# A change to a kernel

A Trainium2 kernel in raw Bass. Each change is traced through the code before it is run; then its result is given, and at the end why.

## The inputs

The reference program's inputs, by name, type and shape:

~~~text
L0_attn_x: float32 [4, 1024, 128]
L0_attn_w_q: float32 [128, 1024]
L0_attn_w_k: float32 [128, 1024]
L0_attn_w_v: float32 [128, 1024]
L0_attn_w_proj: float32 [1024, 128]
L0_attn_b_proj: float32 [128]
L0_attn_ln_gamma: float32 [128]
L0_attn_ln_beta: float32 [128]
L0_ffn_gate_w: float32 [32, 128]
L0_ffn_gate_bias: float32 [32]
L0_ffn_w_gate: float32 [32, 64, 128]
L0_ffn_w_up: float32 [32, 64, 128]
L0_ffn_w_down: float32 [32, 128, 64]
L0_ffn_sh_gate: float32 [128, 128]
L0_ffn_sh_up: float32 [128, 128]
L0_ffn_sh_down: float32 [128, 128]
L1_attn_W_qkv: float32 [128, 384]
L1_attn_b_qkv: float32 [384]
L1_attn_W_out: float32 [128, 128]
L1_attn_b_out: float32 [128]
L1_ffn_Wg: float32 [128, 8]
L1_ffn_bg: float32 [8]
L1_ffn_W1: float32 [8, 128, 512]
L1_ffn_b1: float32 [8, 512]
L1_ffn_W2: float32 [8, 512, 128]
L1_ffn_b2: float32 [8, 128]
L1_ffn_gamma: float32 [128]
L1_ffn_beta: float32 [128]
L2_attn_A_real: float32 [128]
L2_attn_A_imag: float32 [128]
L2_attn_B_real: float32 [128]
L2_attn_B_imag: float32 [128]
L2_attn_C_real: float32 [128]
L2_attn_C_imag: float32 [128]
L2_attn_D: float32 [128]
L2_ffn_w_router: float32 [128, 8]
L2_ffn_b_router: float32 [8]
L2_ffn_w1: float32 [8, 128, 512]
L2_ffn_b1: float32 [8, 512]
L2_ffn_w2: float32 [8, 512, 128]
L2_ffn_b2: float32 [8, 128]
L3_attn_Wq: float32 [128, 256]
L3_attn_bq: float32 [256]
L3_attn_Wk: float32 [128, 256]
L3_attn_bk: float32 [256]
L3_attn_Wv: float32 [128, 256]
L3_attn_bv: float32 [256]
L3_attn_Wg: float32 [128, 256]
L3_attn_bg: float32 [256]
L3_attn_Wo: float32 [256, 128]
L3_attn_bo: float32 [128]
L3_ffn_index_b: int32 [256]
L3_ffn_index_t: int32 [256]
L3_ffn_sw1: float32 [64, 128]
L3_ffn_sb1: float32 [64]
L3_ffn_sw2: float32 [64, 128]
L3_ffn_sb2: float32 [64]
L3_ffn_sw3: float32 [128, 64]
L3_ffn_sb3: float32 [128]
L3_ffn_s_ln_g: float32 [64]
L3_ffn_s_ln_b: float32 [64]
L3_ffn_sg_w: float32 [1, 128]
L3_ffn_sg_b: float32 [1]
L3_ffn_eg_w: float32 [8, 128]
L3_ffn_eg_b: float32 [8]
L3_ffn_exp_bias: float32 [8]
L3_ffn_ew1: float32 [8, 64, 128]
L3_ffn_eb1: float32 [8, 64]
L3_ffn_ew2: float32 [8, 64, 128]
L3_ffn_eb2: float32 [8, 64]
L3_ffn_ew3: float32 [8, 128, 64]
L3_ffn_eb3: float32 [8, 128]
L3_ffn_sel_ln_g: float32 [64]
L3_ffn_sel_ln_b: float32 [64]
~~~

## The kernel

This version passes the check below. Parts that the changes do not touch are left out, as marked.

~~~python
import concourse.bass as bass
from concourse import mybir
from contextlib import ExitStack
F32 = mybir.dt.float32
F16 = mybir.dt.float16
BF16 = mybir.dt.bfloat16
I32 = mybir.dt.int32
U32 = mybir.dt.uint32
ALU = mybir.AluOpType
ACT = mybir.ActivationFunctionType
AX = mybir.AxisListType
P = 128
D = 128
BATCH, SEQ = 4, 1024
TOK = BATCH * SEQ
NT = TOK // P
CH = 512
NCH = TOK // CH
TPC = CH // P
# ... lines 20 to 23 left out
class Stage:
# ... lines 25 to 33 left out
    def sb(self, name, shape, dt=F32):
        return self.stack.enter_context(self.nc.sbuf_tensor(f"{self.name}_{name}", shape, dt))
    def ps(self, name, shape, dt=F32):
        return self.stack.enter_context(self.nc.psum_tensor(f"{self.name}_{name}", shape, dt))
    def sem(self, name):
        self.sems.append(self.nc.alloc_semaphore(f"{self.name}_{name}"))
        return self.sems[-1]
# ... lines 41 to 44 left out
        self.eng, self.sem, self.n = eng, sem, 0
    def __call__(self, ins, base=0):
# ... lines 47 to 56 left out
        block = st.block()
        @block.gpsimd
        def _(pool):
            nc.gpsimd.memset(ident[:], 0.0).then_inc(cleared, 1)
            pool.wait_ge(cleared, 1)
            nc.gpsimd.affine_select(out=ident[:], in_=ident[:], compare_op=ALU.not_equal, fill=1.0, base=0,
                                    pattern=[[-1, P]], channel_multiplier=1).then_inc(made, 1)
            pool.wait_ge(made, 1)
# ... lines 65 to 82 left out
        self.dve, self.link = dve, Chain(dve, self.step)
    def statistics(self, g):
        V, c = self.nc.vector, self.own(g)
# ... lines 86 to 94 left out
        V, c = self.nc.vector, self.own(g)
        self.dve.wait_ge(self.std_ready, g + 1)
        self.link(V.reciprocal(self.rstd[:, c], self.std[:, c]))
        V.scalar_tensor_tensor(out=self.shift[:, c].unsqueeze(2), in0=self.moments[:, c, 0:1], scalar=-1.0, in1=self.rstd[:, c].unsqueeze(2),
                               op0=ALU.mult, op1=ALU.mult).then_inc(self.scale_ready, 1)
    def normalise_first(self):
        V = self.nc.vector
# ... lines 102 to 125 left out
def wide_attention_stage(nc, xnT, normed_by, w_q, w_k, w_v, o_d, sums_d, inv_d, max_d, w_d):
# ... lines 127 to 129 left out
    KT = SEQ // P
# ... lines 131 to 138 left out
    X_SCALE, W_SCALE = 2.0 ** 4, 2.0 ** 6
    MADE = 1.0 / (X_SCALE * W_SCALE)
    SCALE = {"q": HD ** -0.5 * MADE, "k": MADE, "v": MADE}
    PARTS = ((0, 0), (0, 1), (1, 0))
    PIECES = (("k", 0), ("k", 1), ("q", 0), ("q", 1), ("v", 0), ("v", 1))
# ... lines 144 to 153 left out
    with Stage(nc, "attn0") as st:
# ... lines 155 to 160 left out
        shift, sel = st.sb("shift", [P, 2, SEQ], BF16), st.sb("sel", [P, P], BF16)
# ... lines 162 to 164 left out
        sums, flat, invB = st.sb("sums", [P, CH]), st.sb("flat", [P, NC * heads * CH // P]), st.sb("invB", [P, NC, CH])
# ... lines 166 to 182 left out
        block = st.block()
        INS = 4
        rows_of = lambda h: slice(h * HD, (h + 1) * HD)
        def iterations(eng, body):
            body(0, 0, True, False)
            with eng.Fori(0, (NI - 2) // 2) as j:
                body(2 * j + 1, 1, False, False)
                body(2 * j + 2, 0, False, False)
            body(NI - 1, 1, False, True)
# ... lines 192 to 236 left out
            def body(i, slot, first, final):
                if not final:
                    sp.wait_ge(made, len(PIECES) * (i + 1))
                    load_in(i + 2, slot, w_d)
                lower(i, slot, 1)
                if not first:
                    factors(i - 1, 1 - slot)
                if not final:
                    lower(i + 1, 1 - slot, 0)
                if not first:
                    store(i - 1, 1 - slot)
# ... lines 248 to 301 left out
        def _(pe):
# ... lines 303 to 323 left out
            def look(i, slot, m, first):
                t, half = divmod(m, 2)
# ... lines 326 to 345 left out
            def project(i, slot, n, first=False):
                what, half = PIECES[n]
# ... lines 348 to 435 left out
        def _(act):
# ... lines 437 to 442 left out
            def take(i, slot, n, first=False):
                what, half = PIECES[n]
# ... lines 445 to 478 left out
            def high(n):
                src, parts, scale = inputs()[n]
                if n < 1 or n > 3:
                    act.wait_ge(norm.evacuated, max(n - 3, 0) + 1)
                nc.scalar.activation(parts[0], src, ACT.Copy, scale=scale).then_inc(all_hi, 1)
# ... lines 484 to 511 left out
        def _(dve):
            V = nc.vector
            def maximum(i, m, first=False):
                t, half = divmod(m, 2)
                dve.wait_ge(peeked, U * i + m + 1)
                V.tensor_reduce(half_max[:, :, t, half], first_look(m) if first else peek[:], AX.X, ALU.max, negate=True).then_inc(maxed, 1)
# ... lines 518 to 527 left out
            def take_low(i, slot, n, first=False):
                what, half = PIECES[n]
                dve.wait_ge(hi_ready, 4 * i + n + 1)
                own = (slice(None), slot, WHICH[what], slice(half * CH, (half + 1) * CH))
                V.scalar_tensor_tensor(out=lo[own], in0=first_piece(n) if first else small[:], scalar=SCALE[what], in1=hi[own],
                                       op0=ALU.mult, op1=ALU.subtract).then_inc(lo_ready, 1)
# ... lines 534 to 562 left out
            def low(n):
                src, parts, scale = inputs()[n]
# ... lines 565 to 592 left out
def narrow_attention_stage(nc, ident, q_d, k_d, v_d, o_d, l_d, max_d, beside):
    HEADS, R = 16, 8
    HG = 4
    PAIR = 2
    NP = HG // PAIR
# ... lines 598 to 603 left out
    KT = SEQ // P
# ... lines 605 to 612 left out
    HALF_ITEMS = U // NQ
# ... lines 614 to 619 left out
    with Stage(nc, "attn1") as st:
# ... lines 621 to 632 left out
        stored = [st.sem(f"stored{half}") for half in range(NQ)]
        peeked, maxed, merged, max_ready, scored, exped, weighed, read_out = (
            st.sem(n) for n in ("peeked", "maxed", "merged", "max_ready", "scored", "exped", "weighed", "read_out"))
        block = st.block()
# ... lines 637 to 642 left out
        def iterations(eng, body):
            body(0, 0, True, False)
            with eng.Fori(0, LOOPS) as j:
                body(2 * j + 1, 1, False, False)
                body(2 * j + 2, 0, False, False)
            body(NI - 1, 1, False, True)
        @block.sync
        def _(sp):
            def load(i, slot, first=False):
                b, g = i // NG, i % NG
                for dst, src, order in ((qe, q_d, Q_PARTS), (ke, k_d, K_PARTS)):
                    if first and dst is ke:
                        sp.wait_ge(ones_made, 2 * PAIR)
                    for blk, part in enumerate(order):
                        parts = src[part][bass.ds(g * HG * R, HG * R), bass.ds(b * SEQ, SEQ)].rearrange("(m n r) t -> n r m t", n=PAIR, r=R)
                        for n in range(PAIR):
                            sp.dma_start(dst[n * ROWS + blk * R:n * ROWS + (blk + 1) * R, slot, :, :], parts[n]).then_inc(loaded[slot], DMA)
# ... lines 660 to 675 left out
            def store(i, half):
                b, g = i // NG, i % NG
                sp.wait_ge(read_out, NQ * i + half + 1)
                for first, count, dst in ((0, R, o_d), (R, 1, l_d)):
                    for h in range(HG):
                        sp.dma_start(dst.rearrange("(g h r) t -> h g r t", h=HG, r=count)[
                                         h, bass.ds(g, 1), :, bass.ds(b * SEQ + half * CH, CH)].rearrange("a r t -> (a r) t"),
                                     out[h * COL + first:h * COL + first + count, half, :]).then_inc(stored[half], DMA)
            def body(i, slot, first, final, aside):
                if not final:
                    if not first:
                        sp.wait_ge(scored, U * i)
                    load(i + 1, 1 - slot)
                    if not first:
                        sp.wait_ge(weighed, U * i)
                    load_v(i + 1, 1 - slot)
                shift(i, slot, 1)
                if not first:
                    store(i - 1, 1)
                aside()
                store(i, 0)
                if not final:
                    shift(i + 1, 1 - slot, 0)
# ... lines 699 to 711 left out
            for half in range(NQ):
                sp.wait_ge(stored[half], 1 + DMA * STORES * NI)
        @block.gpsimd
        def _(pool):
            nc.gpsimd.memset(v[:], 1.0).then_inc(cleared, 1)
            for c in range(NQ):
                nc.gpsimd.memset(nmax[:, c, :], 0.0).then_inc(cleared, 1)
            for half in range(NQ):
                nc.gpsimd.memset(out[:, half, 0:1], 0.0).then_inc(stored[half], 1)
            def hold(n):
                pool.wait_ge(scored, U * (n // SENDS) + LEAD + n % SENDS * (U - LEAD) // SENDS)
            job.run(pool, nc, hold)
        @block.tensor
        def _(pe):
            mm = nc.tensor.matmul
            def look(i, slot, m, first):
                c, pair, t, half = m // HALF_ITEMS, m // KT % NP, m // HALF_ITEMS * TPC + m % KT // 2, m % 2
# ... lines 729 to 763 left out
            def body(i, slot, first, final):
                for k in range(U):
                    scores(i, slot, k, first)
                    n, n_slot, m = item_beside(i, slot, k)
                    if not (final and n_slot != slot):
                        look(n, n_slot, m, False)
                    if k >= BEHIND:
                        weigh(i, slot, k - BEHIND, first)
                    elif not first:
                        weigh(i - 1, 1 - slot, k - BEHIND + U, False)
# ... lines 774 to 779 left out
        def _(act):
            def read(i, half):
                act.wait_ge(weighed, U * i + (half + 1) * KT * NP)
                act.wait_ge(stored[half], 1 + DMA * STORES * i)
                nc.scalar.activation(out[:, half, :], acc[:], ACT.Copy).then_inc(read_out, 1)
            def body(i, slot, first, final):
                for k in range(U):
                    act.wait_ge(scored, U * i + k + 1)
                    if k % NP == 0 and not (first and PAIR * k < NPROB):
                        act.wait_ge(weighed, U * i + k + NP - NP * NPROB // HG)
                    for n in range(PAIR * k, PAIR * (k + 1)):
                        nc.scalar.activation(prob[:, n % NPROB, :], score[:, n % RING, :], ACT.Exp).then_inc(exped, 1)
                    if k == BEHIND - 1 and not first:
                        read(i - 1, 1)
                    elif k == U // 2 + BEHIND - 1:
                        read(i, 0)
# ... lines 796 to 799 left out
        def _(dve):
            V = nc.vector
            def maximum(i, m):
                c, pair, t, half = m // HALF_ITEMS, m // KT % NP, m // HALF_ITEMS * TPC + m % KT // 2, m % 2
# ... lines 804 to 815 left out
            def body(i, slot, first, final):
                for k in range(U):
                    n, n_slot, m = item_beside(i, slot, k)
                    if final and n_slot != slot:
                        return
                    maximum(n, m)
                    if m == U - 1:
                        merge(n, 1, not first)
                    elif m == HALF_ITEMS - 1:
                        merge(n, 0, True)
# ... lines 826 to 837 left out
def output_projection(nc, name, o_d, sums_d, scale, w, bias, residual, s, beside=None):
    KH = o_d.shape[0] // P
    with Stage(nc, name) as st:
# ... lines 841 to 843 left out
        sums = st.sb("sums", [P, 2, KH, CH]) if sums_d is not None else None
# ... lines 845 to 850 left out
        block = st.block()
        def iterations(eng, body):
            body(0, 0, True)
            body(1, 1, True)
            with eng.Fori(1, NCH // 2) as j:
                body(2 * j, 0, False)
                body(2 * j + 1, 1, False)
        @block.gpsimd
        def _(pool):
            if job:
                job.run(pool, nc)
        @block.sync
        def _(sp):
            if job:
                job.load(sp)
            sp.dma_start(wt[:], w.rearrange("(k p) d -> p k d", p=P)).then_inc(consts, DMA)
            sp.dma_start(bias_b[:], broadcast_rows(bias)).then_inc(consts, DMA)
            def load(i, slot, first):
                if not first:
                    sp.wait_ge(projected, i - 1)
                sp.dma_start(o[:, slot, :, :], o_d.rearrange("(k p) t -> p k t", p=P)[:, :, bass.ds(i * CH, CH)]
                             ).then_inc(o_loaded[slot], DMA)
                if sums_d is not None:
                    sp.dma_start(sums[:, slot, :, :], sums_d.rearrange("(k p) t -> p k t", p=P)[:, :, bass.ds(i * CH, CH)]
                                 ).then_inc(o_loaded[slot], DMA)
            iterations(sp, load)
        @block.tensor
        def _(pe):
            pe.wait_ge(consts, 2 * DMA)
            def body(i, slot, first):
                if sums_d is not None:
                    pe.wait_ge(divided, i + 2)
                else:
                    pe.wait_ge(o_loaded[slot], DMA * ((i - slot) // 2 + 1))
                if not first:
                    pe.wait_ge(summed, i - 1)
                for t in range(TPC):
                    for h in range(KH):
                        last = nc.tensor.matmul(acc[:, slot, t, :], o[:, slot, h, t * P:(t + 1) * P], wt[:, h, :],
                                                start=(h == 0), stop=(h == KH - 1))
                last.then_inc(projected, 1)
            iterations(pe, body)
        @block.vector
        def _(dve):
# ... lines 895 to 902 left out
            def body(i, slot, first):
                if sums_d is not None:
                    divide(i, slot)
                dve.wait_ge(projected, i + 1)
                if residual and not first:
                    dve.wait_ge(summed, i - 1)
                own = s[:, bass.ds(i * TPC, TPC), :]
                ins = nc.vector.tensor_tensor(y[:, slot, :, :] if residual else own, acc[:, slot, :, :],
                                              bias_b[:].unsqueeze(1).to_broadcast([P, TPC, D]), ALU.add)
                if residual:
                    ins.then_inc(biased, 1)
                    dve.wait_ge(biased, i + 1)
                    ins = nc.vector.tensor_tensor(own, own, y[:, slot, :, :], ALU.add)
                ins.then_inc(summed, 1)
            iterations(dve, body)
# ... lines 918 to 924 stand in the diff
        y = st.sb("y", [P, 2, TPC, D])
# ... lines 926 to 933 stand in the diff
        before = st.sb("before", [P, 8, 8])
        rank = st.sb("rank", [P, NT, 8])
        red = st.sb("red", [P, NT])
        cT = gated.cT
# ... lines 938 to 944 stand in the diff
        names = ("router_in", "made", "w_turned", "w_ready", "logits", "route_step", "scored", "parts_ready", "b_turned", "b_copied")
        (router_in, made, w_turned, w_ready, logits, route_step, scored, parts_ready, b_turned, b_copied) = (st.sem(n) for n in names)
        gated_in = st.sem("gated_in")
        block = st.block()
        @block.sync
        def _(sp):
            sp.dma_start(wr[:], router).then_inc(router_in, DMA)
            sp.dma_start(router_b[:], broadcast_rows(router_bias)).then_inc(router_in, DMA)
            job.load(sp)
            sp.wait_ge(router_in, 2 * DMA)
            sp.dma_start(wt[:], w.rearrange("(k p) d -> p k d", p=P)).then_inc(consts, DMA)
            sp.dma_start(bias_b[:], broadcast_rows(bias)).then_inc(consts, DMA)
            for i in range(NCH):
                if i >= 2:
                    sp.wait_ge(projected, i - 1)
                sp.dma_start(o[:, i % 2, :, :], o_d.rearrange("(k p) t -> p k t", p=P)[:, :, i * CH:(i + 1) * CH]
                             ).then_inc(o_loaded[i % 2], DMA)
            gated.load(sp, gated_in)
            job.store(sp)
            sp.wait_ge(gated_in, gated.LOADS * DMA)
        @block.gpsimd
        def _(pool):
            nc.gpsimd.memset(before[:], 1.0).then_inc(made, 1)
            nc.gpsimd.tensor_copy(ident16[:], ident[:]).then_inc(made, 1)
            pool.wait_ge(made, 2)
            nc.gpsimd.affine_select(out=before[:], in_=before[:], compare_op=ALU.is_ge, fill=0.0, base=-1,
                                    pattern=[[1, 8], [-1, 8]], channel_multiplier=0).then_inc(made, 1)
            job.square(pool, nc)
            gated.select(pool, made, 3)
        @block.tensor
        def _(pe):
# ... lines 976 to 979 left out
                last = nc.tensor.matmul(lg[:, t, :], xnT[:, t * P:(t + 1) * P], wT[:], start=True, stop=True)
            last.then_inc(logits, 1)
            pe.wait_ge(consts, 2 * DMA)
            def turn_weights():
                pe.wait_ge(made, 3)
                pe.wait_ge(parts_ready, 1)
# ... lines 986 to 992 stand in the diff
                if i == NCH - 1:
                    turn_weights()
                pe.wait_ge(o_loaded[i % 2], DMA * (i // 2 + 1))
                if i >= 2:
                    pe.wait_ge(summed, i - 1)
                for t in range(TPC):
# ... lines 999 to 1003 left out
        def _(act):
            job.root(act, nc)
            act.wait_ge(logits, 1)
            nc.scalar.activation(score[:], lg[:], ACT.Sigmoid).then_inc(scored, 1)
        @block.vector
        def _(dve):
# ... lines 1010 to 1024 left out
            def group_scores():
                dve.wait_ge(made, 3)
                dve.wait_ge(scored, 1)
                link(V.tensor_tensor(tmp[:], score[:], router_b[:].unsqueeze(1).to_broadcast(full), ALU.add))
                member = lambda j: tmp[:].rearrange("p t (g m) -> p (t g) m", m=4)[:, :, j]
# ... lines 1030 to 1044 left out
            def rank_groups():
# ... lines 1046 to 1050 left out
                link(V.tensor_tensor(tmp[:].rearrange("p t (g m) -> p (t g) m", m=4), tmp[:].rearrange("p t (g m) -> p (t g) m", m=4),
                                     over(rank[:].rearrange("p t g -> p (t g)").unsqueeze(2), [P, NT * 8, 4]), ALU.mult))
            def find_best():
                for t in range(NT):
                    last = V.max(best[:, t, :], tmp[:, t, :])
                link(last)
            def mark_best():
                for t in range(NT):
                    last = V.match_replace(pick[:, t, :], best[:, t, :], tmp[:, t, :], TAKEN)
                link(last)
            def weights():
                link(V.tensor_scalar(pick[:], pick[:], TAKEN / 2, None, ALU.is_lt))
                link(V.tensor_tensor(pick[:], pick[:], score[:], ALU.mult))
                link(V.reduce_sum(red[:], pick[:], AX.X))
                link(V.tensor_scalar(red[:], red[:], 1e-20, None, ALU.add))
                link(V.reciprocal(red[:], red[:]))
# ... lines 1067 to 1077 stand in the diff
            for k in range(3):
                job.double(dve, k)
            dve.wait_ge(consts, 2 * DMA)
            group_scores()
            compare_groups()
            take(0)
            rank_groups()
# ... lines 1085 to 1096 left out
            for n in range(NT // 8):
                dve.wait_ge(b_turned, n + 1)
                V.tensor_copy(cT[:, n * 8 * P:(n + 1) * 8 * P].rearrange("r (t p) -> r t p", p=P), trb[:, n % 2, :, :]).then_inc(b_copied, 1)
# ... lines 1100 to 1105 left out
def combine_stage(nc, name, ident, x, s, s_norm, f_d, f_turned, f_norm, x_out, xn_d, xnT):
# ... lines 1107 to 1110 left out
    picks = not f_turned and f_d.shape[0] == 2 * TOK
    last_stage = x_out is not None
    with Stage(nc, name) as st:
# ... lines 1114 to 1125 left out
        summed, gated, x_ready = (st.sem(n) for n in ("summed", "gated", "x_ready"))
        turned, evacuated, stored = (st.sem(n) for n in ("turned", "evacuated", "stored"))
        block = st.block()
# ... lines 1129 to 1131 left out
        def _(sp):
            for g in range(NG):
                for j, dst in enumerate((f, f2) if picks else () if f_turned else (f,)):
                    sp.dma_start(dst[:, grp(g), :], rows(f_d[j * TOK:(j + 1) * TOK, :])[:, grp(g), :]).then_inc(loaded[g], DMA)
# ... lines 1136 to 1148 left out
        def _(dve):
# ... lines 1150 to 1181 left out
            def combine(g):
                dve.wait_ge(gated, g + 1)
# ... lines 1184 to 1221 left out
        def _(pe):
            def turn_f(g):
                if g >= 2:
                    pe.wait_ge(gated, g - 1)
# ... lines 1226 to 1242 left out
        def _(act):
# ... lines 1244 to 1251 left out
            def silu(g):
# ... lines 1253 to 1262 left out
                nc.scalar.activation(gate[:, g % 2, :, :], ftp[:, g % 2, :, :] if f_turned else f[:, grp(g), :], ACT.Silu).then_inc(gated, 1)
# ... lines 1264 to 1284 left out
                    silu(g + 1)
                if not last_stage:
                    if g:
                        evacuate(g - 1)
                    norm_x(g)
            if not last_stage:
                evacuate(NG - 1)
# ... lines 1292 to 1309 stand in the diff
                self.nc.gpsimd.affine_select(out=own, in_=own, compare_op=ALU.is_ge, fill=0.0, base=base,
                                             pattern=[[sign, self.NSEL * P]], channel_multiplier=-sign * width).then_inc(made, 1)
                n += 1
    def load(self, sp, loaded):
        w_gate, w_up, w_down, sh_gate, sh_up, sh_down = self.weights
        for n, (src, sh) in enumerate(((w_gate, sh_gate), (w_up, sh_up), (w_down, sh_down))):
            own = self.raw[:, n, 0:self.HT - 1, :]
# ... lines 1317 to 1320 left out
            sp.dma_start(self.raw[:, n, self.HT - 1, :], sh).then_inc(loaded, DMA)
def gated_experts_stage(nc, ident, xnT, gated, fT):
    E = 32
    HT = 17
    NSEL = gated.NSEL
    X_SCALE, W_SCALE, H_SCALE = 2.0 ** 4, 2.0 ** 7, 2.0 ** 6
    UP = X_SCALE * W_SCALE
    PARTS = ((0, 0), (0, 1), (1, 0))
    PIECE = 256
    NX, AHEAD, EACH = TOK // PIECE, 2 * CH // PIECE, 6
    raw, cT, sel = gated.raw, gated.cT, gated.sel
    assert AHEAD + 2 * EACH == NX and 2 * EACH < HT
    with Stage(nc, "experts0") as st:
        x_parts = [st.sb(f"x{n}", [P, TOK], F16) for n in range(2)]
# ... lines 1335 to 1345 stand in the diff
        first_up, second_up, w_turned, w_high, w_split, x_high, x_split = (
            st.sem(n) for n in ("first_up", "second_up", "w_turned", "w_high", "w_split", "x_high", "x_split"))
        block = st.block()
        def iterations(eng, body):
            body(0, 0, True)
            body(1, 1, False)
            with eng.Fori(1, NCH // 2) as j:
                body(2 * j, 0, False)
                body(2 * j + 1, 1, False)
        def turned(n):
            return up[n % 4 // 2][:, n % 2, :]
        def piece(n):
            return (slice(None), slice(n * PIECE, (n + 1) * PIECE))
        def piece_at(i, k):
            return AHEAD + i * EACH + k // 2 - 1 if isinstance(i, int) and k % 2 == 0 and 2 <= k <= 2 * EACH else None
        def before(i, k, back):
            return (i, k - back, 0) if k >= back else (i - 1, k - back + HT, 1)
        st.sems.append(gated.stored)
# ... lines 1364 to 1369 stand in the diff
            for m in range(3):
                for t in range(HT):
                    if t % 4 == 0 and n >= 4:
                        pe.wait_ge(w_split, n - 3)
                    last = nc.tensor.transpose(turned(n)[:, t % 4 * P:(t % 4 + 1) * P], raw[:, m, t, :], ident[:])
                    if t % 4 == 3 or t == HT - 1:
# ... lines 1376 to 1379 left out
            def product(out, ws, cols, xs, own, start, stop):
                for n, (pw, px) in enumerate(PARTS):
                    ins = nc.tensor.matmul(out, ws[pw][:, cols], xs[px][own], start=start and n == 0, stop=stop and n == 2)
                return ins
            def down(i, slot, k):
                pe.wait_ge(h_split, i * HT + k + 1)
                if k == 0 and not (isinstance(i, int) and i == 0):
# ... lines 1387 to 1392 stand in the diff
                    pe.wait_ge(x_split, NX)
                for k in range(HT):
# ... lines 1395 to 1409 stand in the diff
            iterations(pe, body)
            for k in (HT - 2, HT - 1):
                down(NCH - 1, 1, k)
        @block.scalar
        def _(act):
            def split_high(b):
                nc.scalar.activation(x_parts[0][piece(b)], xnT[piece(b)], ACT.Copy, scale=X_SCALE).then_inc(x_high, 1)
# ... lines 1417 to 1419 left out
            for dst in (up_w[0][0], up_w[1][0], down_w[0]):
                for t in range(0, HT, 4):
                    width = min(4, HT - t) * P
# ... lines 1423 to 1426 left out
            def high(i, slot, k, any_before):
                s = (slot * HT + k) % 2
                act.wait_ge(mixed, i * HT + k + 1)
                if any_before:
                    act.wait_ge(summed, i * HT + k - 1)
                nc.scalar.activation(h_parts[0][:, s, :], h[:, s, :], ACT.Copy).then_inc(h_high, 1)
            def copy_out(i):
                act.wait_ge(summed, (i + 1) * HT)
                nc.scalar.activation(fT[:, bass.ds(i * CH, CH)], acc[:], ACT.Copy, scale=1.0 / (H_SCALE * W_SCALE)).then_inc(copied, 1)
            def body(i, slot, first):
                for k in range(HT):
                    s = (slot * HT + k) % 2
                    n = i * HT + k
                    act.wait_ge(first_up, n + 1)
                    if not (first and k < 2):
                        act.wait_ge(mixed, n - 1)
                    nc.scalar.activation(a[:, s, :], up[0][:, s, :], ACT.Silu, scale=1.0 / UP).then_inc(acted, 1)
                    if piece_at(i, k) is not None:
                        split_high(piece_at(i, k))
                    if not (first and k == 0):
                        c, m, other = before(i, k, 1)
                        high(c, slot ^ other, m, not (first and k < 3))
                    if k == 2 and not first:
                        copy_out(i - 1)
            iterations(act, body)
            high(NCH - 1, 1, HT - 1, True)
            copy_out(NCH - 1)
        @block.vector
        def _(dve):
            V = nc.vector
            def split_low(b):
                dve.wait_ge(x_high, b + 1)
                V.scalar_tensor_tensor(out=x_parts[1][piece(b)], in0=xnT[piece(b)], scalar=X_SCALE, in1=x_parts[0][piece(b)],
                                       op0=ALU.mult, op1=ALU.subtract).then_inc(x_split, 1)
# ... lines 1461 to 1463 left out
            for high, low in (*up_w, down_w):
                for t in range(0, HT, 4):
                    own = (slice(None), slice(t * P, min(t + 4, HT) * P))
                    dve.wait_ge(w_high, n + 1)
                    V.scalar_tensor_tensor(out=low[own], in0=turned(n)[:, 0:min(4, HT - t) * P], scalar=W_SCALE, in1=high[own],
                                           op0=ALU.mult, op1=ALU.subtract).then_inc(w_split, 1)
                    n += 1
            def low_part(i, slot, k):
                s = (slot * HT + k) % 2
                dve.wait_ge(h_high, i * HT + k + 1)
                V.scalar_tensor_tensor(out=h_parts[1][:, s, :], in0=h[:, s, :], scalar=1.0, in1=h_parts[0][:, s, :],
                                       op0=ALU.mult, op1=ALU.subtract).then_inc(h_split, 1)
            def body(i, slot, first):
                for k in range(HT):
                    s = (slot * HT + k) % 2
                    n = i * HT + k
                    dve.wait_ge(acted, n + 1)
                    dve.wait_ge(second_up, n + 1)
                    if not (first and k < 2):
                        dve.wait_ge(h_split, n - 1)
# ... lines 1484 to 1490 stand in the diff
                        low_part(c, slot ^ other, m)
                    if piece_at(i, k) is not None:
                        split_low(piece_at(i, k))
            iterations(dve, body)
            low_part(NCH - 1, 1, HT - 1)
class ExpertWeights:
    LOADS = 1
    def __init__(self, ctx, nc, name, weights_d):
        self.weights_d = weights_d
        E, _, F = weights_d[0].shape
        self.w2 = ctx.enter_context(nc.sbuf_tensor(f"{name}_w2", [P, E * F], F32))
# ... lines 1502 to 1504 left out
    def load_one(self, sp, e, loaded):
        w2_d = self.weights_d[2]
        F = w2_d.shape[1]
        sp.dma_start(self.w2[:, bass.ds(e * F, F)].rearrange("p (k d) -> p k d", d=D),
                     w2_d[bass.ds(e, 1)].rearrange("a (k p) d -> p (a k) d", p=P)).then_inc(loaded, DMA)
class RowScatter:
    def __init__(self, st, held, send_d, share_d, xs_d, weights, blank_d=None):
# ... lines 1512 to 1527 left out
    def clear(self, sp, n):
        sp.dma_start(self.blank_d[bass.ds(n * P * BLANK, P * BLANK), :].rearrange("(p r) d -> p (r d)", p=P), self.blank[:]
# ... lines 1530 to 1554 left out
class DividedProjection:
# ... lines 1556 to 1561 left out
        self.o, self.inv, self.sums = st.sb("attn_o", [P, TOK]), st.sb("attn_inv", [P, NCH, CH]), st.sb("attn_sums", [P, CH])
# ... lines 1563 to 1575 left out
    def spread(self, sp):
        sp.wait_ge(self.inverted, 1)
        sp.dma_start(self.pieces(self.inv_d), self.sums[:]).then_inc(self.inv_out, DMA)
        sp.wait_ge(self.inv_out, DMA)
        for i in range(NCH):
            sp.dma_start(self.inv[:, i, :], self.inv_d[:, i * CH:(i + 1) * CH].unsqueeze(1).to_broadcast([self.heads, P // self.heads, CH])
                         ).then_inc(self.inv_in[i], DMA)
    def invert(self, dve):
        V = self.nc.vector
# ... lines 1585 to 1591 left out
        own = slice(i * CH, (i + 1) * CH)
# ... lines 1593 to 1604 left out
        own = self.tiles(r)
        self.nc.vector.tensor_tensor(self.s[:, own[0]:own[-1] + 1, :], bank[:].rearrange("p (t d) -> p t d", d=D),
                                     self.bias_b[:].unsqueeze(1).to_broadcast([P, len(own), D]), ALU.add).then_inc(self.summed, 1)
def sorted_experts_stage(nc, name, ident, blocks, xs_d, expert_d, weights, y_d, beside=None):
    E = 8
    F = 4 * D
# ... lines 1611 to 1614 left out
    with Stage(nc, name) as st:
# ... lines 1616 to 1626 left out
        up = st.ps("up", [P, 2, F])
# ... lines 1628 to 1633 left out
        block = st.block()
        NCONST = 3
        def iterations(eng, body, between=None):
            for u in range(UNROLL):
                body(u, u, True, False)
            START = 3 if between else 1
            for n in range(1, START):
                for u in range(UNROLL):
                    body(UNROLL * n + u, u, False, False)
            if between:
                between()
            with eng.Fori(START, NL - 1) as j:
                for u in range(UNROLL):
                    body(UNROLL * j + u, u, False, False)
            for u in range(UNROLL):
                body(blocks - UNROLL + u, u, False, True)
# ... lines 1650 to 1652 left out
        def _(sp):
# ... lines 1654 to 1658 left out
            def load_x(n, u):
                sp.wait_ge(x_turned, n - UNROLL + 1)
                sp.wait_ge(kept, n - UNROLL + 1)
                sp.dma_start(x[:, u, :], xs_d[bass.ds(n * P, P), :]).then_inc(loaded[u], DMA)
            def load_w1(n, u, first=False):
# ... lines 1664 to 1666 left out
                sp.dma_start(w1[:, u, :], w1_d[bass.ds(e, 1)].rearrange("a d f -> d (a f)")).then_inc(w1_in[u], DMA)
# ... lines 1668 to 1727 left out
            def body(n, u, first, final):
                s = u % 2
                if not (final and u >= UNROLL - 2):
                    turn_x(n + 2, (u + 2) % UNROLL, True)
                if not (final and u == UNROLL - 1):
                    project(n + 1, (u + 1) % UNROLL, not (first and u == 0))
                if not (first and u == 0):
                    down(n - 1, 1 - s, not (first and u < 3))
# ... lines 1736 to 1748 left out
        def _(act):
# ... lines 1750 to 1754 left out
            def body(n, u, first, final):
                s = u % 2
                e = expert_of(act, n)
                act.wait_ge(projected, n + 1)
                if not (first and u < 2):
                    act.wait_ge(summed, n - 1)
                for k in range(FT):
                    own = slice(k * P, (k + 1) * P)
                    nc.scalar.activation(hidT[:, s, own], up[:, s, own], ACT.Gelu, bias=b1[:, bass.ds(e * FT + k, 1)]).then_inc(gelu_done, 1)
                if not (final and u >= UNROLL - 2):
                    copy_x(n + 2, s, True)
# ... lines 1766 to 1770 left out
        def _(dve):
            V = nc.vector
            def finish(n, s):
# ... lines 1774 to 1776 left out
                V.tensor_scalar(b2_share[:, s, :], b2[:, bass.ds(e * D, D)], share, None, ALU.mult).then_inc(b2_ready, 1)
# ... lines 1778 to 1781 left out
            def body(n, u, first, final):
                s = u % 2
                if not (first and u == 0):
                    finish(n - 1, 1 - s)
# ... lines 1786 to 1804 left out
def dispatch_and_project_stage(nc, xnT, w, bias, blocks, xs_d, send_d, weight_d, expert_d, w_qkv, b_qkv, q_d, k_d, v_d):
# ... lines 1806 to 1809 left out
    E = 8
    NZ = 4
    with Stage(nc, "proj1") as st:
        wq, b_col, bv_b = st.sb("wq", [P, 3 * D]), st.sb("b_col", [P, 2]), st.sb("bv_b", [P, D])
        rest = st.sb("rest", [P, 2, CH])
        part = [st.sb(f"part{n}", [P, 2, TOK], BF16) for n in range(3)]
# ... lines 1816 to 1823 left out
        before = st.sb("before", [P, E, E])
        earlier, ones = st.sb("earlier", [P, P]), st.sb("ones", [P, P])
# ... lines 1826 to 1828 left out
        spread = st.sb("spread", [P, E, E])
        slot, wsel = st.sb("slot", [P, 2, NT]), st.sb("wsel", [P, 2, NT])
        send_i = st.sb("send_i", [P, 2, NT], I32)
        first_i, first = st.sb("first_i", [P, blocks], I32), st.sb("first", [P, blocks])
        past, owner, owner_i = st.sb("past", [1, blocks, E]), st.sb("owner", [1, blocks]), st.sb("owner_i", [1, blocks], I32)
        ps = st.ps("ps", [P, SLOTS, CH])
# ... lines 1835 to 1837 left out
        w_in, consts, filled, high, rested, middle, low, v_ready, stored = (st.sem(n) for n in names)
# ... lines 1839 to 1842 left out
        block = st.block()
        @block.sync
        def _(sp):
# ... lines 1846 to 1855 left out
            for b in range(BATCH):
                cols = slice(b * SEQ, (b + 1) * SEQ)
                for j, dst in enumerate((q_d, k_d)):
                    sp.wait_ge(low, 2 * CPB * (b + 1) - 1 + j)
                    for which in range(3):
                        sp.dma_start(dst[which][:, cols], part[which][:, j, cols]).then_inc(stored, DMA)
# ... lines 1862 to 1889 left out
        def _(pe):
            mm = nc.tensor.matmul
            def fill(n):
                c, j = divmod(n, 3)
                if n >= SLOTS:
                    c_old, j_old = divmod(n - SLOTS, 3)
                    if j_old < 2:
                        pe.wait_ge(high, 2 * c_old + j_old + 1)
# ... lines 1898 to 1930 left out
        def _(act):
            def first_part(m):
                c, j = divmod(m, 2)
                act.wait_ge(filled, 3 * c + j + 1)
                nc.scalar.activation(part[0][:, j, c * CH:(c + 1) * CH], ps[:, (3 * c + j) % SLOTS, :], ACT.Identity, bias=b_col[:, j:j + 1]
                                     ).then_inc(high, 1)
# ... lines 1937 to 2073 left out
class SsmPowers:
# ... lines 2075 to 2081 left out
        self.tmp, self.tmp2 = st.sb("tmp", [P, SEQ]), st.sb("tmp2", [P, SEQ])
# ... lines 2083 to 2090 left out
        for own in (slice(0, 2), slice(4, 5)):
# ... lines 2092 to 2098 left out
        self.dve, self.V, self.link = dve, nc.vector, Chain(dve, self.step)
        V, link = self.V, self.link
# ... lines 2101 to 2149 left out
        last = self.V.tensor_tensor(self.sn, self.sn, self.t, ALU.mult)
# ... lines 2151 to 2158 left out
        G, link = nc.gpsimd, Chain(pool, self.turn_step)
# ... lines 2160 to 2178 left out
    def double(self, dve, k):
        V, link, n = self.V, self.link, 1 << k
        Er, Ei, tmp, tmp2 = self.kept[:, 0, :], self.kept[:, 1, :], self.tmp, self.tmp2
# ... lines 2182 to 2185 left out
        link(V.scalar_tensor_tensor(out=Er[:, n:2 * n], in0=Ei[:, 0:n], scalar=nsn, in1=tmp[:, 0:n], op0=ALU.mult, op1=ALU.add))
        last = V.scalar_tensor_tensor(out=Ei[:, n:2 * n], in0=Er[:, 0:n], scalar=sn, in1=tmp2[:, 0:n], op0=ALU.mult, op1=ALU.add)
# ... lines 2188 to 2192 left out
    def weigh(self):
        V, link, tmp, tmp2 = self.V, self.link, self.tmp, self.tmp2
        Er, Ei, Wr, Wi = (self.kept[:, n, :] for n in range(4))
        link(V.tensor_scalar(tmp[:], Er, self.wr, None, ALU.mult))
        link(V.scalar_tensor_tensor(out=Wr, in0=Ei, scalar=self.nwi, in1=tmp[:], op0=ALU.mult, op1=ALU.add))
        link(V.tensor_scalar(tmp2[:], Ei, self.wr, None, ALU.mult))
        V.scalar_tensor_tensor(out=Wi, in0=Er, scalar=self.wi, in1=tmp2[:], op0=ALU.mult, op1=ALU.add).then_inc(self.finished, 1)
# ... lines 2200 to 2202 left out
    E = 8
# ... lines 2204 to 2220 left out
        before = st.sb("before", [P, E, E])
# ... lines 2222 to 2226 left out
        slot, kept_pick = st.sb("slot", [P, 2, GT]), st.sb("kept_pick", [P, 2, GT])
# ... lines 2228 to 2246 left out
        block = st.block()
# ... lines 2248 to 2536 left out
class RoutedInputs:
    LOADS = 13
    def __init__(self, ctx, nc, index_b, index_t, sg_w, sg_b, eg_w, eg_b, exp_bias, ew1, eb1, ew2, eb2, ew3, eb3, ln_g, ln_b):
        sb = lambda n, shape, dt=F32: ctx.enter_context(nc.sbuf_tensor(f"chosen_{n}", shape, dt))
        self.M, E, H = index_b.shape[0] // P, 8, 64
        M, F, FT = self.M, E * H, E * H // P
        self.index_b, self.index_t = index_b, index_t
        self.ib, self.it, self.row = (sb(n, [P, M], I32) for n in ("ib", "it", "row"))
# ... lines 2545 to 2550 left out
        one = lambda v: v.rearrange("(a n) -> a n", a=1)
# ... lines 2552 to 2569 left out
        link(V.scalar_tensor_tensor(out=self.fb[:], in0=self.fb[:], scalar=float(SEQ), in1=self.ft[:], op0=ALU.mult, op1=ALU.add))
        V.tensor_copy(self.row[:], self.fb[:]).then_inc(row_ready, 1)
    def at(self, m):
        return bass.IndirectOffsetOnAxis(ap=self.row[:, m:m + 1].bitcast(U32), axis=0)
def linear_and_shared_stage(nc, ident, xnT, Wq, bq, Wk, bk, Wv, bv, Wg, bg, Wo, bo, s, sw1, sb1, sw2, sb2, sw3, sb3, ln_g, ln_b, f_d, chosen, xn_d):
    DH = 256
    HALF = DH // P
    NCHUNK = SEQ // P
    PIECES = 10
    FILLS = PIECES + BATCH
    H = 64
    with Stage(nc, "linattn") as st:
# ... lines 2582 to 2592 left out
        mixed = st.sb("mixed", [P, BATCH, DH])
# ... lines 2594 to 2619 left out
        block = st.block()
# ... lines 2621 to 2918 left out
def routed_ffn_stage(nc, ident, f_d, chosen):
    M = chosen.M
    E, H = 8, 64
    F = E * H
    FT = F // P
    with Stage(nc, "routed") as st:
# ... lines 2925 to 2931 left out
        before = st.sb("before", [P, E, E])
        sc = st.sb("sc", [P, M, E + 1])
        pick, hot, tmp = (st.sb(n, [P, M, E]) for n in ("pick", "hot", "tmp"))
        pair, pair2 = st.sb("pair", [P, M, E, E]), st.sb("pair2", [P, M, E, E])
        two = st.sb("two", [P, M, 2])
# ... lines 2937 to 2948 left out
        block = st.block()
        WTURNS = 3 + 1
        @block.gpsimd
        def _(pool):
            nc.gpsimd.memset(ones[:], 1.0).then_inc(made, 1)
            nc.gpsimd.memset(before[:], 1.0).then_inc(made, 1)
            pool.wait_ge(made, 2)
            nc.gpsimd.affine_select(out=before[:], in_=before[:], compare_op=ALU.is_ge, fill=0.0, base=-1,
                                    pattern=[[1, E], [-1, E]], channel_multiplier=0).then_inc(made, 1)
            for m in range(M):
                pool.indirect_dma_start(out=old[:, m, :], out_offset=None, in_=f_d[:, :], in_offset=chosen.at(m)).then_inc(old_loaded, DMA)
            pool.wait_ge(new_ready, 1)
            for m in range(M):
                pool.indirect_dma_start(out=f_d[:, :], out_offset=chosen.at(m), in_=new[:, m, :], in_offset=None).then_inc(stored, DMA)
            pool.wait_ge(stored, DMA * M)
# ... lines 2964 to 3075 left out
def recurrent_block_kernel(nc, a, out):
# ... lines 3077 to 3086 left out
    with ExitStack() as ctx:
# ... lines 3088 to 3099 left out
        with ExitStack() as held:
            gated = GatedInputs(held, nc, inputs("L0_ffn_", "w_gate w_up w_down sh_gate sh_up sh_down"))
# ... lines 3102 to 3147 left out
~~~

## The check

Each version is built for the chip and then run in the instruction-level simulator with its race detector on. The run must end, and the outputs must be finite and agree with the reference within bounds. A version can fail by a data race, a semaphore race, a deadlock, NaN or inf, wrong values, a read of memory that it has not written, or a refusal by the build. The simulator fills memory that was never written with NaN and refuses most reads of bytes that still belong to an earlier tile.

## Change 1, to the kernel above

~~~diff
--- before.py
+++ after.py
@@ -918,7 +918,6 @@
 def project_and_route_stage(nc, ident, o_d, w, bias, s, xnT, router, router_bias, beside, gated):
     KH = o_d.shape[0] // P
     E = 32
-    PARTS = 3
     with Stage(nc, "out0") as st:
         o = st.sb("o", [P, 2, KH, CH])
         wt, bias_b = st.sb("wt", [P, KH, D]), st.sb("bias_b", [P, D])
@@ -926,8 +925,8 @@
         wr, wT = st.sb("wr", [E, D]), st.sb("wT", [P, E])
         router_b = st.sb("router_b", [P, E])
         score, pick, tmp = (st.sb(n, [P, NT, E]) for n in ("score", "pick", "masked"))
-        parts = st.sb("parts", [P, NT, PARTS, E], BF16)
-        ident16 = st.sb("ident16", [P, P], BF16)
+        parts = st.sb("parts", [P, NT, 2, 2, E], F16)
+        ident16 = st.sb("ident16", [P, P], F16)
         best = st.sb("best", [P, NT, 8])
         gs = [st.sb(f"gs{n}", [P, NT * 8]) for n in range(5)]
         pair, pair2 = st.sb("pair", [P, NT, 8, 8]), st.sb("pair2", [P, NT, 8, 8])
@@ -938,7 +937,7 @@
         acc = st.ps("acc", [P, 2, TPC, D])
         lg = st.ps("lg", [P, NT, E])
         turned_w = st.ps("turned_w", [P, E])
-        trb = st.ps("trb", [PARTS * E, 2, 8, P], BF16)
+        trb = st.ps("trb", [P, 2, 8, P], F16)
         job = beside(st)
         consts, projected, biased, summed = (st.sem(n) for n in ("consts", "projected", "biased", "summed"))
         o_loaded = [st.sem(f"o_loaded{n}") for n in range(2)]
@@ -986,7 +985,7 @@
                 for t in range(NT):
                     if t % 8 == 0 and t >= 16:
                         pe.wait_ge(b_copied, t // 8 - 1)
-                    last = nc.tensor.transpose(trb[:, t // 8 % 2, t % 8, :], parts[:, t, :, :].rearrange("p a e -> p (a e)"), ident16[:])
+                    last = nc.tensor.transpose(trb[:, t // 8 % 2, t % 8, :], parts[:, t, :, :, :].rearrange("p c a e -> p (c a e)"), ident16[:])
                     if t % 8 == 7:
                         last.then_inc(b_turned, 1)
             for i in range(NCH):
@@ -1067,11 +1066,10 @@
                 link(V.tensor_scalar(red[:], red[:], 2.5, None, ALU.mult))
                 link(V.tensor_tensor(pick[:], pick[:], per_tok(red), ALU.mult))
             def split_weights():
-                link(V.tensor_copy(parts[:, :, 0, :], pick[:]))
-                link(V.tensor_tensor(tmp[:], pick[:], parts[:, :, 0, :], ALU.subtract))
-                link(V.tensor_copy(parts[:, :, 1, :], tmp[:]))
-                link(V.tensor_tensor(tmp[:], tmp[:], parts[:, :, 1, :], ALU.subtract))
-                V.tensor_copy(parts[:, :, 2, :], tmp[:]).then_inc(parts_ready, 1)
+                high, low = parts[:, :, 0, 0, :], parts[:, :, 0, 1, :]
+                link(V.tensor_scalar(high, pick[:], gated.SHARE_SCALE, None, ALU.mult))
+                link(V.scalar_tensor_tensor(out=low, in0=pick[:], scalar=gated.SHARE_SCALE, in1=high, op0=ALU.mult, op1=ALU.subtract))
+                V.tensor_copy(parts[:, :, 1, :, :], parts[:, :, 0, :, :]).then_inc(parts_ready, 1)
             dve.wait_ge(w_turned, 1)
             V.tensor_copy(wT[:], turned_w[:]).then_inc(w_ready, 1)
             job.begin(dve, nc)
@@ -1292,18 +1290,20 @@
 class GatedInputs:
     LOADS = 6
     NSEL = 16
+    COPIES = 4
+    SHARE_SCALE = 2.0 ** 10
     def __init__(self, ctx, nc, weights):
         self.HT = 17
         self.nc, self.weights = nc, weights
         self.raw = ctx.enter_context(nc.sbuf_tensor("gated_raw", [P, 3, self.HT, P], F32))
-        self.cT = ctx.enter_context(nc.sbuf_tensor("gated_cT", [96, TOK], BF16))
-        self.sel = ctx.enter_context(nc.sbuf_tensor("gated_sel", [96, self.NSEL * P], BF16))
+        self.cT = ctx.enter_context(nc.sbuf_tensor("gated_cT", [P, TOK], F16))
+        self.sel = ctx.enter_context(nc.sbuf_tensor("gated_sel", [P, self.NSEL * P], F16))
         self.powers = ctx.enter_context(nc.sbuf_tensor("gated_powers", [P, SsmPowers.KEPT, SEQ], F32))
         self.stored = nc.alloc_semaphore("powers_stored")
     def select(self, pool, made, before):
         sel, width, n = self.sel, P // 2, before + 1
         self.nc.gpsimd.memset(sel[:], 1.0).then_inc(made, 1)
-        for part in range(3):
+        for part in range(self.COPIES):
             own = sel[32 * part:32 * part + 32, :]
             for sign, base in ((1, 0), (-1, width - 1)):
                 pool.wait_ge(made, n)
@@ -1335,11 +1335,13 @@
         up_w = [[st.sb(f"up_w{n}{part}", [P, HT * P], F16) for part in range(2)] for n in range(2)]
         down_w = [st.sb(f"down_w{part}", [P, HT * D], F16) for part in range(2)]
         h_parts = [st.sb(f"h{part}", [P, 2, CH], F16) for part in range(2)]
+        here = st.sb("here", [P, 2, CH], F16)
+        brought, spread_out = st.sem("brought"), st.sem("spread_out")
         a = st.sb("a", [P, 2, CH])
         g = st.sb("g", [P, 2, CH])
         h = st.sb("h", [P, 2, CH])
         up = [st.ps(f"up{n}", [P, 2, CH]) for n in range(2)]
-        rep = st.ps("rep", [P, 2, CH])
+        rep = st.ps("rep", [P, 3, CH])
         acc = st.ps("acc", [P, CH])
         acted, tmp_ready, mixed, h_high, h_split, summed, copied = (
             st.sem(n) for n in ("acted", "tmp_ready", "mixed", "h_high", "h_split", "summed", "copied"))
@@ -1364,6 +1366,13 @@
         @block.sync
         def _(sp):
             sp.wait_ge(gated.stored, SsmPowers.STORES * DMA)
+        @block.gpsimd
+        def _(pool):
+            def body(i, slot, first):
+                if not (isinstance(i, int) and i < 2):
+                    pool.wait_ge(spread_out, i - 1)
+                nc.gpsimd.tensor_copy(here[:, slot, :], cT[:, bass.ds(i * CH, CH)]).then_inc(brought, 1)
+            iterations(pool, body)
         @block.tensor
         def _(pe):
             n = 0
@@ -1387,6 +1396,16 @@
                     pe.wait_ge(copied, i)
                 product(acc[:], down_w, slice(k * D, (k + 1) * D), h_parts, (slice(None), (slot * HT + k) % 2, slice(None)),
                         k == 0, k == HT - 1).then_inc(summed, 1)
+            def spread(i, slot, k, first):
+                if k == 0:
+                    pe.wait_ge(brought, i + 1)
+                if not (first and k < 3):
+                    pe.wait_ge(mixed, i * HT + k - 1)
+                for m in (k, k + 1):
+                    half = slice(m % 2 * P // 2, (m % 2 + 1) * P // 2)
+                    last = nc.tensor.matmul(rep[:, m % 3, :], sel[half, m * P:(m + 1) * P], here[half, slot, :], start=True, stop=True)
+                if k == NSEL - 2:
+                    last.then_inc(spread_out, 1)
             def body(i, slot, first):
                 tok = bass.ds(i * CH, CH)
                 if not isinstance(i, int):
@@ -1395,15 +1414,14 @@
                     s = (slot * HT + k) % 2
                     n = i * HT + k
                     own = slice(k * P, (k + 1) * P)
+                    if k % 2 == 0 and k < NSEL:
+                        spread(i, slot, k, first)
                     if not (first and k < 2):
                         pe.wait_ge(acted, n - 1)
                     product(up[0][:, s, :], up_w[0], own, x_parts, (slice(None), tok), True, True).then_inc(first_up, 1)
                     if not (first and k < 2):
                         pe.wait_ge(mixed, n - 1)
-                    ins = product(up[1][:, s, :], up_w[1], own, x_parts, (slice(None), tok), True, True)
-                    if k < NSEL:
-                        ins = nc.tensor.matmul(rep[:, s, :], sel[:, own], cT[:, tok], start=True, stop=True)
-                    ins.then_inc(second_up, 1)
+                    product(up[1][:, s, :], up_w[1], own, x_parts, (slice(None), tok), True, True).then_inc(second_up, 1)
                     if not (first and k < 2):
                         c, m, other = before(i, k, 2)
                         down(c, slot ^ other, m)
@@ -1484,7 +1502,8 @@
                     if k < NSEL:
                         V.tensor_tensor(g[:, s, :], up[1][:, s, :], a[:, s, :], ALU.mult).then_inc(tmp_ready, 1)
                         dve.wait_ge(tmp_ready, i * NSEL + k + 1)
-                    V.scalar_tensor_tensor(out=h[:, s, :], in0=(rep if k < NSEL else up[1])[:, s, :], scalar=H_SCALE / UP,
+                    V.scalar_tensor_tensor(out=h[:, s, :], in0=rep[:, k % 3, :] if k < NSEL else up[1][:, s, :],
+                                           scalar=H_SCALE / (UP * gated.SHARE_SCALE) if k < NSEL else H_SCALE / UP,
                                            in1=(g if k < NSEL else a)[:, s, :], op0=ALU.mult, op1=ALU.mult).then_inc(mixed, 1)
                     if not (first and k == 0):
                         c, m, other = before(i, k, 1)
~~~

### Trace

1. Hunks in the diff's order.
   - out0: `PARTS` is dropped. `parts` becomes [128, 32, 2, 2, 32] F16 and `ident16` becomes F16.
   - out0 PSUM: `trb` becomes [128, 2, 8, 128] F16.
   - The PE transposes take 128 columns instead of 96.
   - `split_weights`: two scaled F16 parts and a duplicate copy.
   - `GatedInputs`: `COPIES`, `SHARE_SCALE`, `cT` and `sel` on 128 partitions in F16, and four select parts.
   - experts0: new SBUF `here`, new semaphores `brought` and `spread_out`, and `rep` grows from 2 to 3 banks.
   - A new gpsimd block copies `cT` chunks into `here`.
   - PE: new `spread`, called at even k; the rep matmul leaves the `second_up` group.
   - DVE: the mix reads `rep[:, k % 3, :]` with a new scalar.

2. Space. `parts` goes from 32·3·32·2 = 6144 to 32·4·32·2 = 8192 bytes, and `here` adds 2·512·2 = 2048. `cT` and `sel` keep their bytes per partition. This growth is small. PSUM in experts0: `up` 2 tensors × 2 banks = 4, `rep` 3, `acc` 1, total 8, which is the whole eight. In out0: `acc` 2, `lg` 32·32·4 = 4096 bytes = 2, `turned_w` 1, `trb` 2·8·128·2 = 4096 bytes = 2, total 7. Both fit.

3. Does the F16 transpose fit its operands? `parts[:, t, :, :, :]` flattens to [128, 128] F16, `ident16` is [128, 128] F16, and the output is [128, 128] F16. Every row of `trb` is written, and each t takes 256 bytes, so eight fill one bank with unit step and even count. The DVE copy to `cT` moves 128 rows by 8·128. The gpsimd cast of `ident` into `ident16` is SBUF to SBUF. Legal.

4. `split_weights`: `high` is linked before `low` reads it, and `low` is linked before the final copy. With c and a indexing copy and part, partition rows become c·64 + a·32 + e, so rows 0-63 hold high then low, and rows 64-127 hold the same again. `parts_ready` is still incremented once, by the last instruction. The magnitude is a share times 1024; normalised shares times 2.5 give at most about 2560, inside F16.

5. `select`: parts 0 to 3 cover rows 0-127, each with its own 32 rows selecting columns 64e to 64e+63. The memset covers all 128 rows. The `made` count rises by two more, and `turn_weights` waits only for 3, which was reached before `select` started. The final scalar, `H_SCALE / (UP * gated.SHARE_SCALE)`, removes the 1024. A K = 64 matmul over either half sums high and low of the right expert. Values are consistent.

6. gpsimd block. i=0 and i=1 fill slots 0 and 1 with no wait. At i=2, `pool.wait_ge(spread_out, i - 1)` asks for 1, the increment on m=15 of item 0, the last reader of slot 0. i=7 asks for 6, the end of item 5, again the same slot. PE waits `brought` ≥ i+1 at k=0. The copies touch only SBUF. `here` is ordered on both sides.

7. Row tiles. At k=0, m=0 uses partitions 0-63 and m=1 uses 64-127, so the two matmuls may run together. Per the Trainium skill's PSUM page, different row tiles may not write one bank together. Banks m % 3 are 0 and 1; at k=2 they are 2 and 0; at k=14 (m=14, 15) they are 2 and 0. A pair always differs, and the following product writes `up`.

8. Does `second_up` still cover the rep data? The rep matmul for k is issued before the product that increments `second_up`. The skill's TensorE page states that matmuls start and complete in program order, so DVE's wait `second_up` ≥ n+1 covers it, for m=k+1 as well.

9. Are the banks of `rep` free when rewritten? At even k the matmuls write banks k % 3 and (k+1) % 3, last read by mixes k−3 and k−2. The latter needs `mixed` ≥ 17i + k − 1, exactly the printed wait.
   - Middle trip, i=3, k=6: m=6 bank 0 (reader 3), m=7 bank 1 (reader 4). Mix 4 done means 51+5 = 56; the wait asks 51+5 = 56. Closed.
   - Item boundary, i=1, k=0: banks 0 and 1, last read by m=15 and m=13. Mix 15 done is 16; the wait asks 17−1 = 16. Closed.
   - i=7, k=14: banks 2 and 0, readers 11 and 12; mix 12 done is 119+13 = 132, and the wait asks 132. Closed.

10. The first item escapes that wait through `if not (first and k < 3):`. For i=0, k=0 it writes m=0 into bank 0 and m=1 into bank 1, both fresh. For i=0, k=2 the guard is again false, and `for m in (k, k + 1)` gives m=2 in bank 2, fresh, and m=3 in bank 3 % 3 = 0. Bank 0 holds the shares of k=0, which DVE reads through `in0=rep[:, k % 3, :]`. The needed condition is `mixed` ≥ 1, which is 17·0 + 2 − 1, the value the skipped wait would have asked.

11. Could another wait cover it? PE order for item 0: `brought` ≥ 1, m=0, m=1, products of k=0, products of k=1, m=2, m=3. At k=0 and k=1, `if not (first and k < 2)` skips the `acted` and `mixed` waits, and `down(c, slot ^ other, m)` is skipped too. At k=2, `spread` stands before `pe.wait_ge(acted, n - 1)` and before `pe.wait_ge(mixed, n - 1)`. `pe.wait_ge(x_split, NX)` is only for a non-integer i. `brought` comes from gpsimd, which does not wait on DVE mixes. Waits made during weight preparation precede mix 0 entirely. Nothing orders the read of mix 0 before the write of m=3.

12. Is overlap plausible in time? After `second_up` = 1, DVE still has the gate multiply and then the mix, each over 512 elements, with one operand in PSUM. PE meanwhile has six 512-column products, then m=2 and m=3. The two lengths are comparable, and no semaphore fixes the order. The bytes are the same bank on the same partitions, so this is a data race, and also a possible collision of a TensorE write with a VectorE read.

13. Weighing: build, space, values and the `here` handshake hold. The m=3 write into `rep` bank 0 in the first item is unordered on every schedule, and the detector should report it before any output comparison. Wrong shares for k=0 would only be a later consequence. The forecast is a data race.

Verdict before the run: it fails with a data race (chance of passing: 4 in 100).

### Result

The version failed with a data race.

~~~text
PsumBankConflict: PSUM bank conflict (core 0): PE WRITE(experts0_rep) and the earlier PE WRITE(experts0_rep) both use PSUM bank 4, partitions 0-31, and nothing orders them: the earlier instruction is PE instruction #8981 and engine PE is only synchronized with PE instructions through #8980. PSUM collision: two Tensor Engine matmuls from different row tiles (stationary operands at SBUF partitions 0 and 64, tiling mode 64x128) write the same PSUM bank quadrant (partitions 0-127 and 0-127) without ordering. The PE array runs different row tiles of one tiling mode concurrently; on trn2 this is NRT error 1004 (PSUM_COLLISION) at 4 or more fp32 columns per matmul and silently wrong sums at 1-2 columns.
Prior Instruction I-4402 :  PE Matmult wait:S[experts0_brought]>=1 out=[dt.float32@experts0_rep_set:[[1536, 128], [1, 512]]] in=[dt.float16@experts0_here_set:[[1024, 64], [1, 512]], dt.float16@gated_sel_set:[[2048, 64], [1, 128]]] start_tensor_calc=True stop_tensor_calc=True tile_size=(64, 128) tile_position=(0, 0) 
Current Instruction I-4417 :  PE Matmult out=[dt.float32@experts0_rep_set:[[1536, 128], [1, 512]]] in=[dt.float16@experts0_here_set+65536:[[1024, 64], [1, 512]], dt.float16@gated_sel_set+131456:[[2048, 64], [1, 128]]] start_tensor_calc=True stop_tensor_calc=True tile_size=(64, 128) tile_position=(64, 0) 
~~~

## Trying a fix

Step 10 found this fault. I-4417, at `sel` offset +131456 = 64·2048 + 3·128, is m=3; I-4402 is m=0. Both write `rep` bank 0, PSUM bank 4, from row tiles 64 and 0. The guard `k < 3` skips the wait at k=2; only k=0 may be exempt.

~~~diff
--- before.py
+++ after.py
@@ -1400,5 +1400,5 @@
                 if k == 0:
                     pe.wait_ge(brought, i + 1)
-                if not (first and k < 3):
+                if not (first and k < 2):
                     pe.wait_ge(mixed, i * HT + k - 1)
                 for m in (k, k + 1):
~~~

At i=0, k=2 the PE now waits for `mixed` ≥ 1. Mix 0 itself waited for `second_up` ≥ 1, incremented after m=0, so both the old write and its read precede m=3. Mix 0 needs only products of k=0, already issued, so the wait cannot close a cycle. Later pairs keep their waits, and no space changes. What remains is a fault hidden in left-out lines or in the F16 values. Chance of passing: 90 in 100.

The patched version passed the check.

The run confirms the guard `k < 2` in the simulator; the patched version was not run on a chip. It cures the fault with exactly the count needed. The PE gives up only its freedom to run ahead of mix 0 at k=2 of the first item. The forecast's "needs only products of k=0" is too narrow: mix 0 also needs the share matmul m=0 and the scalar engine's `acted`. The wait stands before both matmuls of the call, so it also holds m=2, which writes the fresh bank 2 and did not need it.

## Why change 1 failed

The rule, from the message and the Trainium skill's PSUM page, is that different row tiles of one tiling mode may not write one bank × quadrant together unordered. Before the change, `rep` had two banks and one matmul per k over the same rows, behind `pe.wait_ge(mixed, n - 1)`, whose exemption `first and k < 2` matched the two fresh banks.

On a chip the reported pair probably would not overlap, since the twelve matmuls of the products of k=0 and k=1, each over all 128 rows, stand between the two, and the TensorE page has matmuls start and complete in program order; there it is milder than the message. The same missing wait leaves DVE's read against m=3 unordered, which can collide or return wrong shares (not run).

The trace in hindsight. The forecast was right. Steps 10 and 11 decided it. The pair they named was DVE's read of mix 0 against m=3, while the message reports the earlier PE write; the same wait orders both. Step 7 compared banks only inside one call ("A pair always differs") and so did not compare a new writer with the previous writer of its bank. Step 5's remark that `made` 3 "was reached before `select` started" leans on the left-out body of `job.square`. The patched version's pass agrees with step 9's count of the steady waits, in the simulator.

To carry over. When matmuls from alternating row tiles rotate through PSUM banks, compare each bank's new writer with its previous writer as well as its reader, and run the first-trip guard by hand: with three banks and two matmuls per call, reuse begins in the second call.
